# A change to a kernel

A Trainium2 kernel in Tile for eight cores. Each change is traced through the code before it is run; then its result is given, and at the end why.

## The inputs

From the reference program:

~~~python
kernel_name = 'mk_flamingo_gated_d2_seqx_r8_54fc59'
~~~

The reference program's inputs, by name, type and shape, before any split over the cores:

~~~text
x: bfloat16 [8, 128, 256]
fside_S2_0: bfloat16 [128]
ctx_2048: bfloat16 [8, 128, 256]
mask_Bx1x2048_fk1: bfloat16 [8, 1, 256]
g_xattn: bfloat16 [2]
g_ffn: bfloat16 [2]
L0_xattn_k: bfloat16 [16, 256]
L0_ffn_kernel: bfloat16 [256, 256]
L0_ffn_bias: bfloat16 [256]
L1_xattn_Wq: bfloat16 [128, 128]
L1_xattn_bq: bfloat16 [128]
L1_xattn_Wk: bfloat16 [128, 128]
L1_xattn_bk: bfloat16 [128]
L1_xattn_Wv: bfloat16 [128, 128]
L1_xattn_bv: bfloat16 [128]
L1_ffn_gate_w: bfloat16 [8, 256]
L1_ffn_w_gate: bfloat16 [8, 256, 176]
L1_ffn_w_up: bfloat16 [8, 256, 176]
L1_ffn_w_down: bfloat16 [8, 176, 256]
L1_ffn_sw_gate: bfloat16 [256, 704]
L1_ffn_sw_up: bfloat16 [256, 704]
L1_ffn_sw_down: bfloat16 [704, 256]
L1_ffn_shared_gate_w: bfloat16 [256, 1]
~~~

## The kernel

This version passes the check below.

~~~python
import numpy as np
import ml_dtypes
import concourse.bass as bass
from concourse import mybir
BF = mybir.dt.bfloat16
F16 = mybir.dt.float16
F32 = mybir.dt.float32
I8 = mybir.dt.int8
ALU = mybir.AluOpType
ACT = mybir.ActivationFunctionType
AX = mybir.AxisListType
P = 128
D = 256
NH0, HD0 = 16, 8
NH1 = 16
NE, FI, FS = 8, 176, 704
OFF = 1536.0
EPS = 1e-5
def input_shard_spec():
    b = ("core_a", "core_b", "hbm")
    return {
        "x": (b, None, None),
        "ctx_2048": (b, None, None),
        "mask_Bx1x2048_fk1": (b, None, None),
    }
def _const_table():
    c = {}
    p = np.arange(P)
    c["exp"] = (p[:, None] % 32 == np.arange(256)[None, :] // 8).astype(float)
    c["tri"] = (p[:, None] + p[None, :] >= 127).astype(float)
    c["ex2"] = (p[:, None] % 16 == np.arange(P)[None, :] // 8).astype(float)
    c["m16"] = (p[:, None] // 16 == np.arange(8)[None, :]).astype(float)
    z = np.zeros((P, 240))
    for hh in range(2):
        for i in range(8):
            for j in range(8):
                z[hh * 64 + i * 8 + j, 112 + hh * 8 + j] = 1.0
    c["sel"] = z
    c["blk"] = (p[:, None] // 8 == p[None, :] // 8).astype(float)
    c["hm"] = ((p[:, None] // 8) % 4 == np.arange(4)[None, :]).astype(float)
    c["ones"] = np.ones((P, P))
    c["zero"] = np.zeros((P, P))
    off, o, cols = {}, 0, []
    for k, v in c.items():
        off[k] = (o, v.shape[1])
        o += v.shape[1]
        cols.append(v)
    return np.concatenate(cols, 1).astype(ml_dtypes.bfloat16), off
def kernel(tc, ins, outs):
    nc = tc.nc
    table, off = _const_table()
    cdram = nc.inline_tensor(table)
    with tc.sbuf_pool(name="work", bufs=1) as wp:
        def st(shape, dt, name, **kw):
            return wp.tile(shape, dt, name=name, **kw)
        every = st([P, 8, D], BF, "every")
        mine = st([P, D], BF, "mine")
        with tc.manual_schedule():
            _body(tc, nc, ins, st, off, cdram, mine)
        ov = outs[0][:, :, :].rearrange("r p f -> p r f")
        parts = [slice(n, n + 32) for n in range(0, P, 32)]
        with tc.collective(replica_groups=[list(range(8))], shared_outs=[every[:]], sems=len(parts)) as cc:
            for n, hf in enumerate(parts):
                cc.remote_dma_broadcast_einops(every[hf], mine[hf], remote_sem=cc.sems[n], repeat="R p f -> S p R f")
            for n, hf in enumerate(parts):
                cc.wait_inc(cc.sems[n], 16, acquire=[every[hf]])
        for hf in parts:
            nc.sync.dma_start(out=ov[hf], in_=every[hf])
def _body(tc, nc, ins, st, off, cdram, mine):
    V_, S_, G_, T_, SY = nc.vector, nc.scalar, nc.gpsimd, nc.tensor, nc.sync
    x_sb = st([P, D], BF, "x_sb")
    c_sb = st([P, D], BF, "c_sb")
    NC1 = off["sel"][0]
    cst = st([P, NC1], BF, "cst")
    cs2 = st([P, off["zero"][0] - NC1], BF, "cs2")
    T_sb = st([P, NH0, D], BF, "T_sb")
    skip = st([P, 1], BF, "skip")
    gts = st([P, 4], BF, "gts")
    kd = ins["L0_xattn_k"][:, :]
    kscr = nc.dram_tensor("kscr", [8, 384], BF)
    kern = st([P, 2, D], BF, "kern")
    b0 = st([P, D], BF, "b0")
    b0c = st([P, 2], BF, "b0c")
    wqkv = st([P, 3, P], BF, "wqkv")
    bqk = st([P, 2], BF, "bqk")
    bv = st([1, P], BF, "bv")
    ms16 = st([P, 2], BF, "ms16")
    mrow = st([1, D], BF, "mrow")
    gw = st([9, D], BF, "gw")
    wg = st([P, NE, 2, FI], BF, "wg")
    wu = st([P, NE, 2, FI], BF, "wu")
    sg = st([P, 2, FS], BF, "sg")
    su = st([P, 2, FS], BF, "su")
    wd = st([P, 11, D], BF, "wd")
    sd = st([P, 6, D], BF, "sd")
    gx, gf, bb, mk = ins["g_xattn"][:], ins["g_ffn"][:], ins["L0_ffn_bias"][:], ins["mask_Bx1x2048_fk1"][0, 0, :]
    def C(k):
        o, n = off[k]
        return cst[:, o : o + n] if o < NC1 else cs2[:, o - NC1 : o - NC1 + n]
    def load_T(h, src, base, step):
        SY.dma_start(out=T_sb[:, h : h + 4, :], in_=bass.AP(tensor=src.tensor, offset=base, ap=[[1, P], [step, 4], [1, D]]))
    SY.dma_start(out=x_sb[:], in_=ins["x"][0, :, :])
    S_.dma_start(out=c_sb[:], in_=ins["ctx_2048"][0, :, :])
    ks = kscr[:, :]
    SY.dma_start(out=b0[:], in_=bass.AP(tensor=bb.tensor, offset=0, ap=[[0, P], [1, D]]))
    load_T(4, kd, 4 * D - 127, D)
    SY.dma_start(out=cst[:], in_=cdram[:, 0:NC1])
    load_T(8, kd, 8 * D - 127, D)
    SY.dma_start(
        out=bass.AP(tensor=ks.tensor, offset=P, ap=[[4 * 384, 2], [384, 4], [1, D]]),
        in_=bass.AP(tensor=kd.tensor, offset=0, ap=[[12 * D, 2], [D, 4], [1, D]]))
    SY.dma_start(out=kscr[:, 0:P], in_=cdram[0:8, off["zero"][0] : off["zero"][0] + P])
    SY.dma_start(out=kern[:], in_=ins["L0_ffn_kernel"][:, :].rearrange("(c p) f -> p c f", p=P))
    SY.dma_start(out=cs2[:], in_=cdram[:, NC1 : off["zero"][0]])
    SY.dma_start(out=b0c[:], in_=bass.AP(tensor=bb.tensor, offset=0, ap=[[1, P], [P, 2]]))
    load_T(12, ks, 4 * 384 + 1, 384)
    load_T(0, ks, 1, 384)
    for n, k in enumerate(["L1_xattn_Wq", "L1_xattn_Wk", "L1_xattn_Wv"]):
        SY.dma_start(out=wqkv[:, n, :], in_=ins[k][:, :])
    SY.dma_start(out=bqk[:, 0:1], in_=ins["L1_xattn_bq"][:].rearrange("(p o) -> p o", o=1))
    SY.dma_start(out=bqk[:, 1:2], in_=ins["L1_xattn_bk"][:].rearrange("(p o) -> p o", o=1))
    SY.dma_start(out=ms16[:], in_=bass.AP(tensor=mk.tensor, offset=mk.offset, ap=[[1, P], [P, 2]]))
    SY.dma_start(out=bv[:], in_=ins["L1_xattn_bv"][:].rearrange("(o p) -> o p", o=1))
    SY.dma_start(out=gw[0:8, :], in_=ins["L1_ffn_gate_w"][:, :])
    SY.dma_start(out=gw[8:9, :], in_=ins["L1_ffn_shared_gate_w"][:, :].rearrange("d o -> o d"))
    SY.dma_start(out=mrow[:], in_=ins["mask_Bx1x2048_fk1"][0, :, :])
    for w, k in ((wg, "L1_ffn_w_gate"), (wu, "L1_ffn_w_up")):
        SY.dma_start(out=w[:].rearrange("p e c i -> p e (c i)"), in_=ins[k][:, :, :].rearrange("e (p c) i -> p e (c i)", c=2))
    SY.dma_start(out=sg[:], in_=ins["L1_ffn_sw_gate"][:, :].rearrange("(p c) i -> p c i", c=2))
    SY.dma_start(out=su[:], in_=ins["L1_ffn_sw_up"][:, :].rearrange("(p c) i -> p c i", c=2))
    SY.dma_start(out=sd[:, 0:5, :], in_=ins["L1_ffn_sw_down"][0 : 5 * P, :].rearrange("(c p) h -> p c h", p=P))
    SY.dma_start(out=sd[64:P, 5, :], in_=ins["L1_ffn_sw_down"][5 * P : FS, :])
    SY.dma_start(
        out=wd[:], in_=ins["L1_ffn_w_down"][:, :, :].rearrange("e i h -> (e i) h").rearrange("(c p) h -> p c h", p=P)
    )
    nhalf = st([P, 1], F32, "nhalf")
    V_.memset(nhalf[:], -0.5)
    warm = st([P, 1], F32, "warm")
    S_.preload_act_table_set("natural_log_exp_and_others")
    eps = st([P, 1], F32, "eps")
    V_.memset(eps[:], EPS)
    ident = st([P, P], BF, "ident")
    identf = st([P, P], F32, "identf")
    zz = st([P, 2 * D], BF, "zz")
    V_.memset(zz[:], 0.0)
    row = st([1, 3, P], F16, "row")
    V_.memset(row[:, 0, :], 1.0)
    V_.memset(row[:, 1:3, :], -OFF)
    G_.memset(ident[:], 1.0)
    G_.affine_select(
        out=ident[:], in_=ident[:], pattern=[[-1, P]], compare_op=ALU.is_equal, fill=0.0, base=0, channel_multiplier=1)
    G_.dma_start(out=skip[:], in_=ins["fside_S2_0"][:].rearrange("(p o) -> p o", o=1))
    G_.dma_start(out=gts[:, 0:2], in_=bass.AP(tensor=gx.tensor, offset=0, ap=[[0, P], [1, 2]]))
    G_.dma_start(out=gts[:, 2:4], in_=bass.AP(tensor=gf.tensor, offset=0, ap=[[0, P], [1, 2]]))
    V_.tensor_copy(out=identf[:], in_=ident[:])
    ident = ident[:]
    dcol = st([1, 8, 10], BF, "dcol")
    V_.memset(dcol[:], 0.0)
    V_.memset(dcol[:, :, 8:9], 1.0)
    magic = st([P, 1], F32, "magic")
    V_.memset(magic[:], 1.0)
    def chunks(ap):
        return ap.rearrange("p (c m) -> p c m", c=2)
    def pow_rstd(var, rs, scale, nm):
        ve = st([P, 1], F32, "ve" + nm)
        G_.tensor_scalar(out=ve[:], in0=var, scalar1=scale, scalar2=EPS, op0=ALU.mult, op1=ALU.add)
        G_.tensor_tensor(out=rs[:], in0=ve[:], in1=nhalf[:], op=ALU.pow)
    def act_rstd(ss, rs):
        S_.activation(out=rs[:], in_=ss[:], func=ACT.Ln, scale=1.0 / D, bias=eps[:])
        S_.activation(out=rs[:], in_=rs[:], func=ACT.Exp, scale=-0.5)
    ps_yc = tc.psum_pool(name="ps_y", bufs=2)
    ps_y = ps_yc.__enter__()
    with (
        tc.psum_pool(name="ps_t", bufs=1) as ps_t,
        tc.psum_pool(name="ps_w", bufs=2) as ps_w,
    ):
        spare = ps_t.tile([P, 2 * D], F32, name="spare", tag="d")
        def busy(n):
            for _ in range(n):
                T_.matmul(spare[:], zz[:, 0:P], zz[:], start=True, stop=True)
        busy(5)
        T_.matmul(spare[:, 0:D], zz[:, 0:P], zz[:, 0:D], start=True, stop=True)
        s6 = st([P, 6], F32, "s6")
        mv = st([P, 2], F32, "mv")
        V_.bn_stats(out=s6[:], in_=x_sb[:])
        V_.bn_aggr(out=mv[:], in_=s6[:])
        v = st([P, 2, P], F32, "v")
        V_.tensor_scalar(out=v[:], in0=chunks(x_sb[:])[:, :, ::-1], scalar1=mv[:, 0:1], scalar2=None, op0=ALU.subtract)
        am = st([P, 4], F32, "am")
        ami = st([P, 4], F32, "ami")
        V_.tensor_reduce(out=am[:, 2:3], in_=b0[:], axis=AX.X, op=ALU.max, apply_absolute_value=True)
        V_.tensor_scalar(out=am[:, 2:3], in0=am[:, 2:3], scalar1=1.0 / 127.0, scalar2=1e-35, op0=ALU.mult, op1=ALU.max)
        V_.reciprocal(out=ami[:, 2:3], in_=am[:, 2:3])
        r0 = st([P, 1], F32, "r0")
        sr = st([P, 1], F32, "sr")
        pow_rstd(mv[:, 1:2], r0, 1.0, "0")
        vc = st([P, 2, P], F32, "vc")
        vx = st([P, 2, P], F16, "vx")
        G_.tensor_tensor(out=vc[:], in0=v[:][:, :, ::-1], in1=chunks(c_sb[:]), op=ALU.mult)
        G_.tensor_tensor(out=sr[:], in0=skip[:], in1=r0[:], op=ALU.mult)
        G_.tensor_scalar(out=vx[:], in0=vc[:], scalar1=0.0, scalar2=sr[:], op0=ALU.add, op1=ALU.mult)
        gt = st([P, 4], F32, "gt")
        cT_ps = ps_t.tile([P, 2, P], BF, name="cT_ps", tag="a")
        cT = st([P, 2, P], BF, "cT")
        cr = st([P, 2, P], BF, "cr")
        for c in range(2):
            S_.copy(out=cr[:, c, :], in_=chunks(c_sb[:])[:, c, ::-1])
        for c in range(2):
            T_.transpose(cT_ps[:, c, :], cr[:, c, :], ident)
        S_.copy(out=cT[:], in_=cT_ps[:])
        vT_ps = ps_t.tile([P, 2, P], F32, name="vT_ps", tag="b")
        for c in range(2):
            T_.transpose(vT_ps[:, c, :], v[:, c, :], identf[:])
        vT2 = spare[:, 0:D].rearrange("p (c a d) -> p c a d", c=2, a=4)
        for c in range(2):
            T_.transpose(spare[:, c * P : (c + 1) * P], v[:, c, :], identf[:])
        T_.matmul(spare[:, D : 2 * D], zz[:, 0:P], zz[:, 0:D], start=True, stop=True)
        vTs = st([P, 2, 64], F32, "vTs")
        vTv = vTs[:].rearrange("p c (a d) -> p c a d", a=2)
        ex2 = st([P, P], F32, "ex2")
        rm = st([P, 8], F32, "rm")
        rx = st([P, 8], F32, "rx")
        S_.copy(out=ex2[:], in_=C("ex2"))
        S_.copy(out=vTv, in_=vT2[:, :, 0::3, :])
        x1r = st([P, 8, D], F32, "x1r")
        xps = {}
        def expand(t2):
            xps[t2] = xp = ps_w.tile([P, 2, D], F32, name="xp", tag="w")
            for n in range(2):
                eo = off["exp"][0] + n * P
                T_.matmul(xp[:, n, :], cst[16 * t2 : 16 * t2 + 32, eo : eo + P], c_sb[16 * t2 : 16 * t2 + 32, :], start=True, stop=True)
        def evac(t2):
            for n in range(2):
                S_.activation(out=x1r[:, t2 + n, :], in_=xps[t2][:, n, :], func=ACT.Copy, scale=rx[:, t2 + n : t2 + n + 1])
        expand(2)
        kv = st([P, 2, NH0, 8, 8], F16, "kv")
        def mkkv(eng, vT, h0, o, cc=(0, 1)):
            for c in cc:
                eng.tensor_tensor(
                    out=kv[:, c, h0 : h0 + 4, :, :],
                    in0=vT[:, c, o : o + 32].rearrange("p (h i) -> p h i", i=8).unsqueeze(3).to_broadcast([P, 4, 8, 8]),
                    in1=cT[:, c, h0 * 8 : h0 * 8 + 32].rearrange("p (h j) -> p h j", j=8).unsqueeze(2).to_broadcast([P, 4, 8, 8]),
                    op=ALU.mult)
        mkkv(V_, vT_ps, 4, 32, (0,))
        V_.tensor_scalar(out=rm[:], in0=C("m16"), scalar1=r0[:], scalar2=None, op0=ALU.mult)
        mkkv(V_, vT_ps, 4, 32, (1,))
        rx_ps = ps_t.tile([P, 8], F32, name="rx_ps", tag="a")
        T_.matmul(rx_ps[:], ex2[:], rm[:], start=True, stop=True)
        S_.copy(out=rx[:], in_=rx_ps[:])
        evac(2)
        S_.activation(out=gt[:], in_=gts[:], func=ACT.Exp, scale=2.0)
        Tt = st([P, 8, P], BF, "Tt")
        tri = C("tri").unsqueeze(1).to_broadcast([P, 4, P])
        V_.tensor_tensor(out=Tt[:, 0:4, :], in0=T_sb[:, 4:8, 0:P], in1=tri, op=ALU.mult)
        G_.tensor_tensor(out=Tt[:, 4:8, :], in0=T_sb[:, 8:12, 0:P], in1=tri, op=ALU.mult)
        mkkv(V_, vT_ps, 8, 64)
        mkkv(G_, vTs, 12, 32)
        mkkv(G_, vTs, 0, 0)
        yx = st([P, 8, D], F16, "yx")
        def conv(t, y_ps, n):
            for hh in range(2):
                h = 2 * t + hh
                o = y_ps[hh * 64 : hh * 64 + 64, n, :]
                l0 = kv[:, 0, h, :, :].rearrange("p i j -> p (i j)")
                l1 = kv[:, 1, h, :, :].rearrange("p i j -> p (i j)")
                if 4 <= h < 12:
                    tr = Tt[:, h - 4, :]
                    T_.matmul(o[:, 0:P], l0, tr, start=True, stop=False, skip_group_check=True)
                    T_.matmul(o[:, P:D], l0, T_sb[:, h, P:D], start=False, stop=False, skip_group_check=True)
                else:
                    tr = T_sb[:, h, 0:P]
                    T_.matmul(o, l0, T_sb[:, h, :], start=True, stop=False, skip_group_check=True)
                T_.matmul(o[:, P:D], l1, tr, start=False, stop=True, skip_group_check=True)
        def gate2(t, y_ps):
            V_.tensor_tensor(out=yx[:, t : t + 2, :], in0=y_ps[:], in1=x1r[:, t : t + 2, :], op=ALU.mult)
        def gate(t, y_ps, n):
            V_.tensor_tensor(out=yx[:, t, :], in0=y_ps[:, n, :], in1=x1r[:, t, :], op=ALU.mult)
        acc = ps_t.tile([P, D], F32, name="acc", tag="c")
        def gather(t, first=False, last=False):
            so = off["sel"][0] - NC1
            T_.matmul(acc[:], cs2[:, so + 112 - 16 * t : so + 240 - 16 * t], yx[:, t, :], start=first, stop=last)
        def y_tile():
            return ps_y.tile([P, 2, D], F32, name="y_ps")
        expand(4)
        evac(4)
        S_.activation(out=gt[:], in_=gt[:], func=ACT.Ln, bias=magic[:])
        ya = y_tile()
        conv(2, ya, 0)
        conv(3, ya, 1)
        S_ps = ps_t.tile([P, D], F32, name="S_ps", tag="b")
        T_.matmul(S_ps[:], C("blk"), vx[:].rearrange("p c m -> p (c m)"), start=True, stop=True)
        kT = ps_t.tile([P, 2, D], BF, name="kT", tag="a")
        for f in range(2):
            for c in range(2):
                T_.transpose(kT[:, f, c * P : (c + 1) * P], kern[:, c, f * P : (f + 1) * P], ident)
        yb = y_tile()
        conv(4, yb, 0)
        conv(5, yb, 1)
        expand(6)
        lnb = st([P, 1], F32, "lnb")
        S_.activation(out=lnb[:], in_=am[:, 2:3], func=ACT.Ln)
        evac(6)
        S_.activation(out=gt[:], in_=gt[:], func=ACT.Exp, scale=-1.0)
        z = st([P, D], F16, "z")
        gate(2, ya, 0)
        gate(3, ya, 1)
        V_.tensor_tensor(out=z[:], in0=S_ps[:], in1=c_sb[:], op=ALU.mult)
        gate2(4, yb)
        expand(0)
        evac(0)
        S_.activation(out=gt[:], in_=gt[:], func=ACT.Identity, scale=-2.0, bias=magic[:])
        gather(2, first=True)
        T_.matmul(acc[:], ident, z[:], start=False, stop=False)
        ya = y_tile()
        conv(6, ya, 0)
        conv(7, ya, 1)
        gather(3)
        V_.tensor_reduce(out=am[:, 0:2], in_=kT[:], axis=AX.X, op=ALU.max, apply_absolute_value=True)
        V_.tensor_scalar(out=am[:, 0:2], in0=am[:, 0:2], scalar1=1.0 / 127.0, scalar2=1e-35, op0=ALU.mult, op1=ALU.max)
        V_.reciprocal(out=ami[:, 0:2], in_=am[:, 0:2])
        gate2(6, ya)
        yb = y_tile()
        conv(0, yb, 0)
        conv(1, yb, 1)
        gather(4)
        gather(5)
        gather(6)
        gather(7)
        gate(0, yb, 0)
        gate(1, yb, 1)
        gather(0)
        gather(1, last=True)
        x1 = st([P, D], F32, "x1")
        sm1 = st([P, 1], F32, "sm1")
        nm1 = st([P, 1], F32, "nm1")
        xc = st([P, D + 1], F32, "xc")
        G_.memset(xc[:, D : D + 1], 1e-35)
        qt = st([P, 2, D], I8, "qt")
        for f in range(2):
            S_.activation(out=qt[:, f, :], in_=kT[:, f, :], func=ACT.Copy, scale=ami[:, f : f + 1])
        V_.scalar_tensor_tensor(out=x1[:], in0=acc[:], scalar=gt[:, 0:1], in1=x_sb[:], op0=ALU.mult, op1=ALU.add, accum_out=sm1[:])
        V_.tensor_scalar(out=nm1[:], in0=sm1[:], scalar1=-1.0 / D, scalar2=None, op0=ALU.mult)
        qb = st([P, 2], I8, "qb")
        qbi = st([P, 2], BF, "qbi")
        G_.tensor_scalar(out=qb[:], in0=b0c[:], scalar1=ami[:, 2:3], scalar2=-127.0, op0=ALU.mult, op1=ALU.max)
        G_.tensor_copy(out=qbi[:], in_=qb[:])
        kq = st([P, 2, D], F16, "kq")
        for f in range(2):
            G_.tensor_scalar(out=kq[:, f, :], in0=qt[:, f, :], scalar1=am[:, f : f + 1], scalar2=0.0, op0=ALU.mult, op1=ALU.add)
        wT_ps = ps_w.tile([P, 3, P], BF, name="wT_ps", tag="w")
        for n in range(3):
            T_.transpose(wT_ps[:, n, :], wqkv[:, n, :], ident)
        wT = st([P, 3, P], BF, "wT")
        S_.copy(out=wT[:], in_=wT_ps[:])
        kqp = ps_t.tile([P, 2, D], F32, name="kqp", tag="a")
        for f in range(2):
            for c in range(2):
                T_.matmul(kqp[:, c, f * P : (f + 1) * P], kq[:, f, c * P : (c + 1) * P], ident, start=True, stop=True)
        qT_ps = ps_t.tile([P, 2, P], F32, name="qT_ps", tag="b")
        T_.matmul(qT_ps[:], row[:, 0, :], row[:, 1:3, :], start=True, stop=False, skip_group_check=True)
        k_ps = ps_w.tile([P, D], F32, name="k_ps", tag="w")
        T_.matmul(k_ps[:], wT[:, 1, :], c_sb[:], start=True, stop=True)
        b0_ps = ps_w.tile([2, D], F32, name="b0_ps", tag="w")
        for c in range(2):
            T_.matmul(b0_ps[:, c * P : (c + 1) * P], qbi[:, c : c + 1].to_broadcast([P, 2]), ident, start=True, stop=True)
        busy(3)
        rs1 = st([P, 1], F32, "rs1")
        vs1 = st([P, 1], F32, "vs1")
        sq = st([P, D], F32, "sq")
        S_.activation(out=sq[:], in_=x1[:], func=ACT.Square, bias=nm1[:], accum_out=vs1[:])
        sd1 = st([P, 1], F32, "sd1")
        S_.activation(out=sd1[:], in_=vs1[:], func=ACT.Ln, scale=1.0 / D, bias=eps[:])
        sb1 = st([P, 1], F32, "sb1")
        S_.activation(out=sb1[:], in_=sd1[:], func=ACT.Exp, scale=0.5, bias=lnb[:])
        S_.activation(out=rs1[:], in_=sd1[:], func=ACT.Exp, scale=-0.5)
        xcc = st([P, D], F32, "xcc")
        V_.tensor_scalar(out=xc[:, 0:D], in0=x1[:], scalar1=nm1[:], scalar2=1.0 / 127.0, op0=ALU.add, op1=ALU.mult)
        G_.tensor_scalar(out=xcc[:], in0=x1[:], scalar1=nm1[:], scalar2=1.0, op0=ALU.add, op1=ALU.mult)
        a0 = st([P, 4], F32, "a0")
        V_.tensor_reduce(out=a0[:, 0:1], in_=xc[:], axis=AX.X, op=ALU.max, apply_absolute_value=True)
        V_.reciprocal(out=a0[:, 1:2], in_=a0[:, 0:1])
        hl = st([P, 2], BF, "hl")
        iv = st([P, 1], F32, "iv")
        G_.tensor_tensor(out=iv[:], in0=sb1[:], in1=a0[:, 1:2], op=ALU.mult)
        G_.tensor_copy(out=hl[:, 0:1], in_=iv[:])
        G_.tensor_tensor(out=hl[:, 1:2], in0=iv[:], in1=hl[:, 0:1], op=ALU.subtract)
        G_.tensor_scalar(out=a0[:, 2:3], in0=a0[:, 0:1], scalar1=rs1[:], scalar2=gt[:, 2:3], op0=ALU.mult, op1=ALU.mult)
        kqd = st([P, 2, D], F16, "kqd")
        S_.copy(out=kqd[:], in_=kqp[:])
        b0r = st([2, D], BF, "b0r")
        S_.copy(out=b0r[:], in_=b0_ps[:])
        q0 = st([P, D], F16, "q0")
        V_.tensor_scalar(out=q0[:], in0=xcc[:], scalar1=a0[:, 1:2], scalar2=OFF, op0=ALU.mult, op1=ALU.add)
        qT = st([P, 2, P], BF, "qT")
        for c in range(2):
            T_.matmul(qT_ps[:, c, :], q0[:, c * P : (c + 1) * P], ident, start=False, stop=True, skip_group_check=True)
        ivr = st([2, P], BF, "ivr")
        T_.matmul(spare[0:2, 0:P], hl[:], ident, start=True, stop=True)
        S_.copy(out=ivr[:], in_=spare[0:2, 0:P])
        V_.tensor_scalar(out=qT[:], in0=qT_ps[:], scalar1=127.0, scalar2=-127.0, op0=ALU.min, op1=ALU.max)
        qa = st([P, 4], F32, "qa")
        V_.tensor_reduce(out=qa[:, 2:3], in_=k_ps[:], axis=AX.X, op=ALU.max, apply_absolute_value=True)
        y2 = ps_t.tile([P, D], F32, name="y2", tag="c")
        for c in range(2):
            T_.matmul(y2[:], qT[:, c, :], kqd[:, c, :], start=(c == 0), stop=False)
        T_.matmul(y2[:], ivr[:], b0r[:], start=False, stop=True)
        yb16 = st([P, D], BF, "yb16")
        yq = st([P, D], I8, "yq")
        e0 = st([P, 3], F32, "e0")
        V_.tensor_scalar(out=yb16[:], in0=y2[:], scalar1=1.0 / 127.0, scalar2=1e-35, op0=ALU.mult, op1=ALU.max, accum_out=e0[:, 0:1])
        V_.reciprocal(out=e0[:, 1:2], in_=e0[:, 0:1])
        bqkf = st([P, 2], F32, "bqkf")
        hmf = st([P, 2, 4], F32, "hmf")
        ms = st([P, 2], F32, "ms")
        tmr = st([1, D], BF, "tmr")
        negm = st([1, D], BF, "negm")
        V = st([P, 2, NH1, 10], F16, "V")
        msg = st([P, 2], F32, "msg")
        G_.tensor_copy(out=ms[:], in_=ms16[:])
        G_.tensor_tensor(out=msg[:], in0=ms[:], in1=gt[:, 1:2].to_broadcast([P, 2]), op=ALU.mult)
        G_.tensor_copy(out=bqkf[:], in_=bqk[:])
        G_.tensor_copy(out=hmf[:, 0, :], in_=C("hm"))
        G_.tensor_scalar(out=hmf[:, 1, :], in0=hmf[:, 0, :], scalar1=bqkf[:, 1:2], scalar2=None, op0=ALU.mult)
        G_.tensor_tensor(out=e0[:, 2:3], in0=e0[:, 0:1], in1=a0[:, 2:3], op=ALU.mult)
        V_.tensor_scalar(out=yq[:], in0=y2[:], scalar1=e0[:, 1:2], scalar2=0.0, op0=ALU.mult, op1=ALU.max)
        x2 = st([P, D], F32, "x2")
        s62 = st([P, 6], F32, "s62")
        mv2 = st([P, 2], F32, "mv2")
        nm2 = mv2[:, 0:1]
        V_.scalar_tensor_tensor(out=x2[:], in0=yq[:], scalar=e0[:, 2:3], in1=x1[:], op0=ALU.mult, op1=ALU.add)
        V_.bn_stats(out=s62[:], in_=x2[:])
        V_.bn_aggr(out=mv2[:], in_=s62[:])
        ones = C("ones")
        v_ps = ps_w.tile([P, 2, P], F32, name="v_ps", tag="w")
        for c in range(2):
            T_.matmul(v_ps[:, c, :], c_sb[:, c * P : (c + 1) * P], wT[:, 2, :], start=True, stop=False)
            T_.matmul(v_ps[:, c, :], ones[0:1, :], bv[:], start=False, stop=True)
        km = st([P, 4, D], F16, "km")
        for j in range(4):
            S_.activation(out=km[:, j, :], in_=k_ps[:], func=ACT.Identity, scale=hmf[:, 0, j : j + 1], bias=hmf[:, 1, j : j + 1])
        for c in range(2):
            S_.activation(
                out=V[:, c, :, 0:8], in_=v_ps[:, c, :].rearrange("p (h d) -> p h d", d=8), func=ACT.Copy, scale=msg[:, c : c + 1])
            G_.tensor_copy(out=V[:, c, :, 8:9], in_=ms[:, c : c + 1].unsqueeze(2).to_broadcast([P, NH1, 1]))
        gT_ps = ps_t.tile([P, 2, 10], BF, name="gT_ps", tag="a")
        for c in range(2):
            T_.transpose(gT_ps[:, c, 0:9], gw[:, c::2], ident[0:9, 0:9])
        gwT = st([P, 2, 9], BF, "gwT")
        S_.copy(out=gwT[:], in_=gT_ps[:, :, 0:9])
        o_ps = [y_tile()[:].rearrange("p n f -> p (n f)") for g in range(2)]
        ov = [o[:, 0:160].rearrange("p (t h e) -> p t h e", t=2, h=8) for o in o_ps]
        nT_ps = o_ps[0][:, D : 2 * D].rearrange("p (c m) -> p c m", c=2)
        xo = o_ps[1][:, D : 2 * D].rearrange("p (m t) -> p t m", t=2)
        nT = st([P, 2, P], F16, "nT")
        on = st([P, 2, NH1, 8], F16, "on")
        den = st([P, 2, NH1], F32, "den")
        def init(banks=(0, 1)):
            for g in banks:
                T_.matmul(o_ps[g][:], zz[:, 0:P], zz[:], start=True, stop=False, skip_group_check=True)
                for t in range(2):
                    T_.matmul(
                        ov[g][:, t, :, :], tmr[:, t::2], dcol[:], start=False, stop=False, skip_group_check=True)
        n2 = st([P, D], F16, "n2")
        rs2 = st([P, 1], F32, "rs2")
        wqr = st([P, P], F16, "wqr")
        S_.activation(out=rs2[:], in_=mv2[:, 1:2], func=ACT.Ln, bias=eps[:])
        S_.activation(out=rs2[:], in_=rs2[:], func=ACT.Exp, scale=-0.5)
        V_.tensor_scalar(out=n2[:], in0=x2[:], scalar1=nm2, scalar2=None, op0=ALU.subtract)
        G_.tensor_scalar(out=tmr[:], in0=mrow[:], scalar1=-1e38, scalar2=1e38, op0=ALU.mult, op1=ALU.add)
        G_.tensor_scalar(out=tmr[:], in0=tmr[:], scalar1=1.0, scalar2=1e-30, op0=ALU.mult, op1=ALU.add)
        G_.tensor_scalar(out=negm[:], in0=mrow[:], scalar1=-1.0, scalar2=1e6 * np.sqrt(8.0), op0=ALU.add, op1=ALU.mult)
        xlo = st([P, D], F16, "xlo")
        G_.tensor_tensor(out=xlo[:], in0=x2[:], in1=n2[:], op=ALU.subtract)
        cen = st([P, 2 * P], F16, "cen")
        G_.memset(cen[:], -1.0 / D)
        G_.tensor_tensor(out=cen[:, P : 2 * P], in0=cen[:, P : 2 * P], in1=ident, op=ALU.add)
        init()
        def add_x2(w):
            T_.matmul(o_ps[1][:, D : 2 * D], ident, w[:], start=False, stop=False, skip_group_check=True)
        def nt_init():
            for c in range(2):
                T_.matmul(nT_ps[:, c, :], n2[:, c::2], ident, start=False, stop=False, skip_group_check=True)
        V_.tensor_scalar(out=wqr[:], in0=wT[:, 0, :], scalar1=rs2[:], scalar2=None, op0=ALU.mult)
        V_.tensor_scalar(out=qa[:, 3:4], in0=bqkf[:, 1:2], scalar1=-1.0, scalar2=bqkf[:, 1:2], op0=ALU.mult, op1=ALU.max)
        V_.tensor_tensor(out=qa[:, 1:2], in0=qa[:, 2:3], in1=qa[:, 3:4], op=ALU.add)
        q_ps = [ps_t.tile([P, P], F32, name="q_ps" + g, tag=g) for g in "bc"]
        q = st([P, D], F16, "q")
        for t in range(2):
            T_.matmul(q_ps[t][:], wqr[:], n2[:, t::2], start=True, stop=True)
        nt_init()
        V_.tensor_scalar(out=q[:, 0:P], in0=q_ps[0][:], scalar1=bqkf[:, 0:1], scalar2=None, op0=ALU.add)
        S_.activation(out=q[:, P:D], in_=q_ps[1][:], func=ACT.Identity, bias=bqkf[:, 0:1])
    isq = 1.0 / np.sqrt(8.0)
    with (
        tc.psum_pool(name="ps_s", bufs=3, reuse_waits="tile") as ps_s,
        tc.sbuf_pool(name="pp", bufs=3) as pp,
    ):
        NG = 8
        sps, pes = {}, {}
        def scores(k):
            j, gg = k // 2, k % 2
            s_ps = sps[k] = ps_s.tile([P, 2, 2, D], F32, name="s_ps")
            for c in range(2):
                for g2 in range(2):
                    r = 32 * (2 * gg + g2)
                    T_.matmul(s_ps[:, g2, c, :], km[r : r + 32, j, c * P : (c + 1) * P], q[r : r + 32, :], start=True, stop=True)
        def expo(k):
            pe = pes[k] = pp.tile([P, 2, 2, D], BF, name="pe")
            S_.activation(out=pe[:], in_=sps[k][:], func=ACT.Exp, scale=isq)
        def pv(k):
            j, gg = k // 2, k % 2
            for g2 in range(2):
                h = 4 * (2 * gg + g2) + j
                for t in range(2):
                    for c in range(2):
                        T_.matmul(
                            ov[gg][:, t, 4 * g2 + j, 0:9], pes[k][:, g2, c, t * P : (t + 1) * P], V[:, c, h, 0:9],
                            start=False, stop=(c == 1), skip_group_check=True)
        def norm(g, sl):
            n = len(range(*sl.indices(8)))
            hd = slice(8 * g + sl.start, 8 * g + sl.stop, sl.step)
            V_.reciprocal(out=den[:, :, hd], in_=ov[g][:, :, sl, 8:9].rearrange("p t h o -> p t (h o)"))
            V_.tensor_tensor(
                out=on[:, :, hd, :], in0=ov[g][:, :, sl, 0:8], in1=den[:, :, hd].unsqueeze(3).to_broadcast([P, 2, n, 8]), op=ALU.mult)
        def nt_add(js):
            def hv(ap):
                return ap.rearrange("p (a j) d -> p a j d", j=4)[:, :, js, :]
            for t, c in ((0, 0), (1, 1), (0, 1), (1, 0)):
                T_.matmul(
                    hv(nT_ps[:, c, :].rearrange("p (h d) -> p h d", d=8)), cen[:, P : 2 * P] if c == t else cen[:, 0:P], hv(on[:, t, :, :]),
                    start=False, stop=True, skip_group_check=True)
        def nt_copy(js):
            def hv(ap):
                return ap.rearrange("p c (a j d) -> p (c a) j d", a=4, j=4)[:, :, js, :]
            V_.tensor_copy(out=hv(nT[:]), in_=hv(nT_ps))
        def hs(k):
            return k % 2, slice(k // 2, k // 2 + 5, 4)
        qk = st([P, 1], BF, "qk")
        bd = st([1, 1], F32, "bd")
        flag = st([1, 1], mybir.dt.int32, "flag")
        V_.tensor_reduce(out=qa[:, 0:1], in_=q[:], axis=AX.X, op=ALU.max, apply_absolute_value=True)
        V_.tensor_tensor(out=qk[:], in0=qa[:, 0:1], in1=qa[:, 1:2], op=ALU.mult)
        for k in range(3):
            scores(k)
        add_x2(n2)
        add_x2(xlo)
        T_.matmul(o_ps[1][0:1, 160:176], qk[:], C("blk")[:, ::8], start=False, stop=True, skip_group_check=True)
        V_.tensor_reduce(out=bd[:], in_=o_ps[1][0:1, 160:176], axis=AX.X, op=ALU.max)
        V_.tensor_scalar(out=flag[:], in0=bd[:], scalar1=60.0 / isq, scalar2=None, op0=ALU.is_le)
        E = mybir.EngineType
        for k in range(NG - 1):
            expo(k)
            if k == 4:
                ok = nc.values_load(flag[0:1, 0:1], engines=[E.PE, E.DVE, E.Activation, E.Pool, E.SP], min_val=0, max_val=1)
            pv(k)
            if k == 4:
                nt_add(slice(0, 2))
            if k + 3 < NG:
                scores(k + 3)
            if k < NG - 2:
                norm(*hs(k))
            if k == 4:
                nt_copy(slice(0, 2))
        expo(NG - 1)
        with tc.If(ok < 1, preferred_fallthrough_block=False):
            init()
            qm = st([P, 4, D], F16, "qm")
            V_.memset(qm[:], 0.0)
            for a in range(4):
                V_.tensor_copy(out=qm[32 * a : 32 * a + 32, a, :], in_=q[32 * a : 32 * a + 32, :])
            with tc.For_i(0, 4) as j:
                for a in range(4):
                    s_ps = ps_s.tile([P, 2, 2, D], F32, name="s_ps")
                    mx = st([P, 2], F32, "mx", bufs=2)
                    pr = st([P, 2, D], BF, "pr", bufs=2)
                    pT = pes[NG - 1][:, a - 2, :, :] if a >= 2 else st([P, 2, D], BF, "pT", bufs=2)[:]
                    for t in range(2):
                        T_.matmul(s_ps[:, 0, t, :], qm[:, a, t * P : (t + 1) * P], km[:, bass.ds(j, 1), :], start=True, stop=False)
                        T_.matmul(s_ps[:, 0, t, :], ones[0:1, :], negm[:], start=False, stop=True)
                    V_.tensor_reduce(out=mx[:], in_=s_ps[:, 0, :, :], axis=AX.X, op=ALU.max)
                    V_.tensor_scalar(out=mx[:], in0=mx[:], scalar1=-isq, scalar2=None, op0=ALU.mult)
                    for t in range(2):
                        S_.activation(out=pr[:, t, :], in_=s_ps[:, 0, t, :], func=ACT.Exp, scale=isq, bias=mx[:, t : t + 1])
                    for t in range(2):
                        for c in range(2):
                            T_.matmul(s_ps[:, 1, t, c * P : (c + 1) * P], pr[:, t, c * P : (c + 1) * P], ident, start=True, stop=True)
                    for c in range(2):
                        V_.tensor_copy(
                            out=pT[:, c, :].rearrange("p (t m) -> p t m", t=2), in_=s_ps[:, 1, :, c * P : (c + 1) * P])
                    for t in range(2):
                        for c in range(2):
                            T_.matmul(
                                ov[a // 2][:, t, bass.ds(j + 4 * (a % 2), 1), 0:9], pT[:, c, t * P : (t + 1) * P], V[:, c, bass.ds(j + 4 * a, 1), 0:9],
                                start=False, stop=(c == 1), skip_group_check=True)
            for g in range(2):
                norm(g, slice(0, 8, 1))
            nt_init()
            nt_add(slice(0, 2))
            nt_copy(slice(0, 2))
            init((1,))
            add_x2(n2)
            add_x2(xlo)
        norm(*hs(NG - 2))
        pv(NG - 1)
        norm(*hs(NG - 1))
        S_.activation(out=warm[:], in_=nhalf[:], func=ACT.Silu)
        nt_add(slice(2, 4))
        nt_copy(slice(2, 4))
        for t in range(2):
            T_.matmul(
                xo[:, t, :], on[:, t, :, :].rearrange("p h d -> p (h d)"), ident, start=False, stop=True, skip_group_check=True)
        x3 = st([P, D], F32, "x3")
        s63 = st([P, 6], F32, "s63")
        mv3 = st([P, 2], F32, "mv3")
        V_.bn_stats(out=s63[:], in_=o_ps[1][:, D : 2 * D])
        V_.bn_aggr(out=mv3[:], in_=s63[:])
        S_.copy(out=x3[:], in_=o_ps[1][:, D : 2 * D])
    ps_yc.__exit__(None, None, None)
    with (
        tc.psum_pool(name="ps_f", bufs=1, reuse_waits="tile") as ps_f,
        tc.psum_pool(name="ps_g", bufs=2, reuse_waits="tile") as ps_g,
        tc.psum_pool(name="ps_u", bufs=3, reuse_waits="tile") as ps_u,
    ):
        rs = st([P, 3], F32, "rs3")
        ve3 = st([P, 1], F32, "ve3")
        G_.tensor_scalar(out=ve3[:], in0=mv3[:, 1:2], scalar1=1.0, scalar2=EPS, op0=ALU.mult, op1=ALU.add)
        G_.tensor_tensor(out=rs[:, 0:1], in0=ve3[:], in1=nhalf[:], op=ALU.pow)
        fb = ps_f.tile([P, 2 * D], F32, name="fb")
        f_ps, r_ps = fb[:, 0:D], fb[:, 0:9]
        spare = ps_f.tile([P, 2 * D], F32, name="spare", tag="t", bufs=2)
        def busy(n):
            for _ in range(n):
                T_.matmul(spare[:], zz[:, 0:P], zz[:], start=True, stop=True)
        for c in range(2):
            T_.matmul(r_ps, nT[:, c, :], gwT[:, c, :], start=(c == 0), stop=(c == 1))
        m8 = st([P, 8], F32, "m8")
        nb = st([P, 1], F32, "nb")
        th = st([P, 9], F32, "th")
        cw = st([P, 9], F32, "cw")
        comb = st([P, 9], F32, "comb")
        V_.max(out=m8[:], in_=r_ps[:, 0:8])
        V_.tensor_scalar(out=rs[:, 1:2], in0=rs[:, 0:1], scalar1=-0.5, scalar2=None, op0=ALU.mult)
        V_.tensor_scalar(out=nb[:], in0=m8[:, 0:1], scalar1=m8[:, 1:2], scalar2=rs[:, 1:2], op0=ALU.add, op1=ALU.mult)
        n3n = st([P, D], F16, "n3n")
        nTn = st([P, 2, P], F16, "nTn")
        V_.tensor_scalar(out=n3n[:], in0=x3[:], scalar1=mv3[:, 0:1], scalar2=rs[:, 0:1], op0=ALU.subtract, op1=ALU.mult)
        h = st([P, 4, 352], BF, "h")
        hT = st([P, 17, P], BF, "hT")
        gps = {}
        cs0 = [0, P, 2 * P, 3 * P, 4 * P, FS - P]
        def gu(n, what="gu"):
            todo = []
            if "g" in what:
                gps[n, 0] = ps_g.tile([P, 384], F32, name="g_ps")
                todo.append((gps[n, 0], wg, sg))
            if "u" in what:
                gps[n, 2] = ps_u.tile([P, 384], F32, name="u_ps")
                todo.append((gps[n, 2], wu, su))
            for ps, wr, ws in todo:
                if n < 4:
                    for c in range(2):
                        T_.matmul(
                            ps[:, 0:352].rearrange("p (e i) -> p e i", e=2), nT[:, c, :], wr[:, 2 * n : 2 * n + 2, c, :], start=(c == 0), stop=(c == 1))
                else:
                    for i in range(3):
                        o = cs0[3 * (n - 4) + i]
                        for c in range(2):
                            T_.matmul(ps[:, i * P : (i + 1) * P], ws[:, c, o : o + P], nTn[:, c, :], start=(c == 0), stop=(c == 1))
        def silu(n):
            sl = gps[n, 1] = st([P, 384], BF, "sl", bufs=3)
            if n < 4:
                S_.activation(out=sl[:, 0:352], in_=gps[n, 0][:, 0:352], func=ACT.Silu, scale=rs[:, 0:1])
            else:
                S_.activation(out=sl[:], in_=gps[n, 0][:], func=ACT.Silu)
        def hmul(n):
            if n < 4:
                for e in range(2):
                    a, b = 176 * e, 176 * e + 176
                    V_.scalar_tensor_tensor(
                        out=h[:, n, a:b], in0=gps[n, 2][:, a:b], scalar=comb[:, 2 * n + e : 2 * n + e + 1], in1=gps[n, 1][:, a:b],
                        op0=ALU.mult, op1=ALU.mult)
            else:
                o = 11 + 3 * (n - 4)
                V_.tensor_tensor(
                    out=hT[:, o : o + 3, :].rearrange("p k m -> p (k m)"), in0=gps[n, 2][:], in1=gps[n, 1][:], op=ALU.mult)
        ends = [0, 2, 5, 8, 11]
        hf = h[:].rearrange("p n i -> p (n i)")
        tps = {}
        def flip(n):
            t_ps = tps[n] = ps_f.tile([P, 3, P], BF, name="t_ps", tag="t", bufs=2)
            for i in range(ends[n], ends[n + 1]):
                T_.transpose(t_ps[:, i - ends[n], :], hf[:, i * P : (i + 1) * P], ident)
        def fcopy(n, eng):
            lo, hi = ends[n], ends[n + 1]
            eng(out=hT[:, lo:hi, :], in_=tps[n][:, 0 : hi - lo, :])
        def down(n):
            for i in range(ends[n], ends[n + 1]):
                T_.matmul(f_ps, hT[:, i, :], wd[:, i, :], start=(i == 0), stop=(i == 10))
        def sdown(out, n):
            for i in range(3 * n, 3 * n + 3):
                r = slice(64, P) if i == 5 else slice(0, P)
                T_.matmul(out, hT[r, 11 + i, :], sd[r, i, :], start=(i == 0), stop=(i == 5))
        SC, VC = S_.copy, V_.tensor_copy
        gu(0)
        gu(1)
        for c in range(2):
            T_.matmul(spare[:, c * P : (c + 1) * P], n3n[:, c::2], ident, start=True, stop=True)
        S_.activation(out=th[:, 0:8], in_=r_ps[:, 0:8], func=ACT.Tanh, scale=rs[:, 0:1], bias=nb[:])
        silu(0)
        silu(1)
        S_.copy(out=nTn[:], in_=spare[:, 0:D].rearrange("p (c m) -> p c m", c=2))
        V_.tensor_scalar(out=cw[:, 0:8], in0=th[:, 0:8], scalar1=1.0, scalar2=rs[:, 1:2], op0=ALU.add, op1=ALU.mult)
        V_.scalar_tensor_tensor(out=comb[:, 0:8], in0=r_ps[:, 0:8], scalar=m8[:, 1:2], in1=cw[:, 0:8], op0=ALU.is_ge, op1=ALU.mult)
        hmul(0)
        gu(2)
        gu(3, "g")
        flip(0)
        silu(2)
        S_.activation(out=th[:, 8:9], in_=r_ps[:, 8:9], func=ACT.Tanh, scale=rs[:, 1:2])
        fcopy(0, SC)
        hmul(1)
        gu(3, "u")
        flip(1)
        down(0)
        silu(3)
        fcopy(1, SC)
        hmul(2)
        gu(4)
        flip(2)
        down(1)
        silu(4)
        fcopy(2, SC)
        hmul(3)
        gu(5)
        flip(3)
        down(2)
        hmul(4)
        silu(5)
        fcopy(3, SC)
        V_.tensor_scalar(out=cw[:, 8:9], in0=th[:, 8:9], scalar1=-0.5, scalar2=0.5, op0=ALU.mult, op1=ALU.add)
        ng = st([P, 1], F32, "ng")
        V_.tensor_scalar(out=ng[:], in0=gt[:, 3:4], scalar1=-1.0, scalar2=None, op0=ALU.mult)
        V_.tensor_tensor(out=comb[:, 8:9], in0=cw[:, 8:9], in1=gt[:, 3:4], op=ALU.mult)
        s_ps = ps_f.tile([P, D], F32, name="sh_ps", tag="t", bufs=2)
        sdown(s_ps[:], 0)
        down(3)
        hmul(5)
        V_.scalar_tensor_tensor(out=x3[:], in0=f_ps, scalar=ng[:], in1=x3[:], op0=ALU.mult, op1=ALU.add)
        sdown(s_ps[:], 1)
        V_.scalar_tensor_tensor(out=mine[:], in0=s_ps[:], scalar=comb[:, 8:9], in1=x3[:], op0=ALU.mult, op1=ALU.add)
~~~

## The check

Each version is built for the chip and then run in the instruction-level simulator with its race detector on. The run must end, and the outputs must be finite and agree with the reference within bounds. A version can fail by a data race, a semaphore race, a deadlock, NaN or inf, wrong values, a read of memory that it has not written, or a refusal by the build. The simulator fills memory that was never written with NaN and refuses most reads of bytes that still belong to an earlier tile. Tile gives a tile its slot at its first write; tiles of one tag take their slots in the order in which the code first writes them, while other ready work may be reordered; a deadlock over slots is found when the kernel is built.

## Change 1, to the kernel above

~~~diff
--- before.py
+++ after.py
@@ -562,6 +562,11 @@
             if k == 4:
                 nt_copy(slice(0, 2))
         expo(NG - 1)
+        idle = ps_s.tile([P, 2, 2, D], F32, name="s_ps")
+        def fill(n):
+            for _ in range(n):
+                T_.matmul(idle[:, 0, 0, 0:P], zz[:, 0:P], zz[:, 0:P], start=True, stop=True)
+        fill(6)
         with tc.If(ok < 1, preferred_fallthrough_block=False):
             init()
             qm = st([P, 4, D], F16, "qm")
@@ -603,12 +608,14 @@
         norm(*hs(NG - 2))
         pv(NG - 1)
         norm(*hs(NG - 1))
+        fill(6)
         S_.activation(out=warm[:], in_=nhalf[:], func=ACT.Silu)
         nt_add(slice(2, 4))
         nt_copy(slice(2, 4))
         for t in range(2):
             T_.matmul(
                 xo[:, t, :], on[:, t, :, :].rearrange("p h d -> p (h d)"), ident, start=False, stop=True, skip_group_check=True)
+        fill(3)
         x3 = st([P, D], F32, "x3")
         s63 = st([P, 6], F32, "s63")
         mv3 = st([P, 2], F32, "mv3")
~~~

### Trace

1. The diff, in order.
 - After `expo(NG - 1)`: a new tile `idle` from `ps_s`, name `s_ps`, shape `[P, 2, 2, D]` F32; a helper `fill(n)` of n matmuls into `idle[:, 0, 0, 0:P]` from `zz`; `fill(6)` before the `tc.If`.
 - After `norm(*hs(NG - 1))`: `fill(6)`.
 - After the two `xo` matmuls: `fill(3)`.
 No semaphore is named, and no existing index or shape changes.

2. Does `idle` open a new tag and overflow PSUM? Its variable differs from its name. In this code `st` makes its SBUF tiles through one `wp.tile(shape, dt, name=name, **kw)`, with shapes from `[1, 1]` to the big weights and the pool's bufs=1, so the explicit name must separate the tags. `idle` therefore shares tag `s_ps`. One tile is 2·2·256·4 = 4096 bytes, two banks; three slots take six banks, and `ps_y` takes two more of one bank each (2·256·4 = 2048). The total is still 8 banks. Space closes.

3. Operands. `zz` is `[P, 2 * D]` BF, written by `V_.memset(zz[:], 0.0)` long before and already read by `busy`. `zz[:, 0:P]` serves as stationary (128 columns) and moving (128 columns). The output is 128 fp32, 512 bytes, inside the first bank of the slot. TensorE writes PSUM in fp32, with start and stop both set. All of this is legal.

4. Which slot does the first write of `idle` get? Tiles of this tag come from `scores(0)` to `scores(7)`, then `idle`. First trips: k=0,1,2 fill three slots; k=3 follows `expo(0)`; middle, k=5 is written at loop trip 2 after `expo(2)`; last, k=7 is written at trip 4 after `expo(4)`. At `fill(6)`, `sps[5]` has its only reader `expo(5)`, `sps[6]` has `expo(6)`, and `sps[7]` has `expo(7)`. All precede `fill` in the code. TensorE waits for a release by ScalarE, and those ACTIVATEs need the score matmuls already issued and nothing that stands after `fill`. No cycle arises here, and the wait for release also keeps the ScalarE read of the old bank apart from the new write.

5. `idle` is live from before the If to `fill(3)`. Does the fallback starve? In `with tc.For_i(0, 4) as j`, each trip makes four `s_ps` tiles for a=0..3. One slot of three is held, so two remain. a=0 takes one and a=1 the other. a=2 needs a's first tile released: its last reader is the VectorE `V_.tensor_copy(out=pT[:, c, :]...)` of a=0, which precedes the a=2 scores and depends only on a=0's transposes. a=3 likewise needs a=1. Trips j=0, 1 and 3 repeat this, since every body tile dies in its body. One slot would already do.

6. That step rests on slots being taken from whichever is free. Were they handed out in strict rotation, `idle` as ninth would sit in slot 2, a=0 in slot 0, a=1 in slot 1, and a=2 would wait for `idle`, whose last writes follow the If: a build deadlock. Tile's scheduler is described as allocating slots from a free pool, which speaks for step 5. The rotation detail is in builder code left out; this remains the main doubt.

7. Does the second `fill(6)` hit live data? `idle` keeps its own slot, so neither fallback tiles nor `sps[7]` share its bytes. `init()` and `nt_init()` write `o_ps`, in `ps_y`. The zero region of a start=True matmul is the whole 2 KiB bank of its output in the written quadrants, per the Trainium skill. That is the first bank of `idle` only, so the open accumulations in `o_ps[0]` and `o_ps[1]` keep their bits.

8. Neighbours on TensorE: `pv(7)`, then `fill(6)`, then `nt_add(slice(2, 4))`, which waits for VectorE's `norm`. That `norm` needs `pv(7)` and `pv(6)`, not `idle`. `fill(3)` follows `xo`; `bn_stats` and `S_.copy` wait on `xo`. No cycle.

9. Reads and reuse. Nothing reads `idle`, so its unwritten remainder is never consumed, and matmuls to it go in program order on TensorE. After `ps_s` closes, its banks go to tiles of `ps_f`, `ps_g` and `ps_u`; each first write is a TensorE matmul or transpose after `fill(3)` in the same queue, and the skill states that MATMULs start and complete in program order. No value of the result changes.

10. Weighing: the riskiest access is the slot of `idle` held across the If, closed by the two remaining slots and a=0's `pT` copies preceding a=2. No certain fault appears. The forecast is a pass; a slot deadlock at build is the alternative.

Verdict before the run: it passes the check (chance of passing: 69 in 100).

### Result

The version deadlocked.

~~~text
concourse.bass_interp.DeadlockException: Deadlock detected!
Tile s_ps_704 (needed by I-679, BassTileConditionalBlock from kernel.py::570) is waiting for a slot of tag 's_ps' (without tag= or offset=, a tile's tag is its name) of pool 'ps_s' (bufs=3); only 1 of that tag's slots is held (by s_ps_672), but this control-flow block can't start until as many are free as its body uses.
If the tiles on a line above must be live at the same time, raise bufs= for their tag or give some of them another tag.
Core 0, ins I-806, InstReciprocal from kernel.py::522 deadlocked waiting for instruction I-790, InstReciprocal from kernel.py::522 to complete in instruction I-806
Core 0, ins I-806, InstReciprocal from kernel.py::522 deadlocked waiting for instruction I-680, InstMatmult from kernel.py::459 to complete in instruction I-806
Core 0, ins I-806, InstReciprocal from kernel.py::522 deadlocked waiting for instruction I-794, InstMatmult from kernel.py::482 to complete in instruction I-806
Core 0, ins I-806, InstReciprocal from kernel.py::522 deadlocked waiting for instruction I-791, InstTensorTensor from kernel.py::523 to complete in instruction I-806
Core 0, ins I-806, InstReciprocal from kernel.py::522 deadlocked waiting for instruction I-725, InstMatmult from kernel.py::597 to complete in instruction I-806
Core 0, ins I-806, InstReciprocal from kernel.py::522 deadlocked waiting for instruction I-681, InstMatmult from kernel.py::461 to complete in instruction I-806
Core 0, ins I-806, InstReciprocal from kernel.py::522 deadlocked waiting for instruction I-747, InstMatmult from kernel.py::597 to complete in instruction I-806
Core 0, ins I-806, InstReciprocal from kernel.py::522 deadlocked waiting for instruction I-798, InstMatmult from kernel.py::529 to complete in instruction I-806
Core 0, ins I-806, InstReciprocal from kernel.py::522 deadlocked waiting for instruction I-795, InstMatmult from kernel.py::482 to complete in instruction I-806
[cut]
~~~

## Trying a fix

The message says that `I-679`, the conditional block at line 570, `with tc.If(ok < 1, ...)` by the hunk's count, cannot start: tag `s_ps` has `bufs=3`, and `s_ps_672` holds one slot. Of this tag the block needs all its body's slots free beforehand. The `a` loop makes four `s_ps` tiles, so the need is likely the whole three, against two free. `s_ps_672` must be `idle`: `sps[5]` to `sps[7]` end with `expo`, while the later `fill(6)` and `fill(3)` keep `idle` live past the If. They cannot run until the block ends. The `idle` line, hoisted out of `fill`, set this off; the waits after it follow, and the list is cut. The repair tried leaves no `s_ps` tile live across the If. PSUM's eight banks are taken, forbidding a fourth slot or another tag, so each `fill` makes its own tile.

~~~diff
--- before.py
+++ after.py
@@ -563,6 +563,6 @@
                 nt_copy(slice(0, 2))
         expo(NG - 1)
-        idle = ps_s.tile([P, 2, 2, D], F32, name="s_ps")
         def fill(n):
+            idle = ps_s.tile([P, 2, 2, D], F32, name="s_ps")
             for _ in range(n):
                 T_.matmul(idle[:, 0, 0, 0:P], zz[:, 0:P], zz[:, 0:P], start=True, stop=True)
~~~

The first tile's last use is now its sixth matmul before the If, so all three slots can be free when the block starts. The two later tiles are first written after the block, when its tiles have ended. PSUM stays at eight banks. All fills still write only their own `s_ps` slot and nothing reads them. A small risk is a tile that is written and never read, or an ordering fault that the deadlock hid; neither looks likely. Chance of passing: 91 in 100.

The patched version passed the check.

The run confirms that `idle` held across the If was the fault. The patched version, which was not run on a chip, cures it for the check: all 15 filler matmuls stay, and it gives up only the one tile shared by the three calls. No other printed place needs mending. "forbidding a fourth slot or another tag" is half false: a fourth slot would not fit, but a tag carved out of the six banks, with `s_ps` cut to two slots, adds none; that variant was not run.

## Why change 1 failed

The deciding rule comes from the message: a control-flow block none of whose tiles of a tag holds a slot yet can't start until as many slots of that tag are free as its body uses, whatever the body releases along the way. The count follows from two builds: three free slots were enough before the change, and two were not, so the body counts for three.

Before the change no `s_ps` tile lived across the If. The last reader, `expo(NG - 1)`, stands before it, so all three slots came free.

On a chip. The build stops while the instructions are being ordered, so no program exists and nothing reaches a chip.

The trace in hindsight. Step 5 went wrong. It asked the right question, "Does the fallback starve?", and then closed it with "One slot of three is held, so two remain" and "One slot would already do". The first is a true count; the false step was to conclude that the block may start with two free. It assumed that slots are handed out trip by trip inside the body, as in straight code.

Step 6 kept a doubt and even named a build deadlock, but by strict rotation, which is not the rule that decided. Step 8's "No cycle" looked at instructions behind the block and not at the block's own start. Step 10 then called the slot held across the If "closed".

Steps 2, 3 and 7 hold: the message confirms that the name is the tag, and bank count, operands and zero region recount correctly. The patched version keeps all of these; it makes three short-lived tiles in place of one long-lived tile.

To carry over. When a change keeps a tile, in PSUM or SBUF, live across a control-flow block such as a `tc.If` whose body does not use that tile, count the slots of its tag that the block's body uses and does not yet hold, and require that many free besides the held one before the block starts. Reuse inside the body does not lower the count to the few live at once: here four tiles on a tag of three slots asked for all three.
